# A change to a kernel

A Trainium2 kernel in raw Bass. Each change is traced through the code before it is run; then its result is given, and at the end why.

## The inputs

The reference program's inputs, by name, type and shape:

~~~text
x: float32 [8, 2048, 64]
adj: int32 [2048, 2048]
L0_gnn_W_w: float32 [64, 64]
L0_gnn_W_b: float32 [64]
L0_gnn_a: float32 [128, 2048]
L1_gnn_Wh: float32 [4, 64, 64]
L1_gnn_bh: float32 [4, 64]
L1_gnn_Wo: float32 [64, 256]
L1_gnn_bo: float32 [64]
L1_gnn_gamma: float32 [64]
L1_gnn_beta: float32 [64]
~~~

## The kernel

This version passes the check below. Parts that the changes do not touch are left out, as marked.

~~~python
from contextlib import ExitStack, contextmanager
import concourse.bass as bass
from concourse import mybir
ALU = mybir.AluOpType
ACT = mybir.ActivationFunctionType
AX = mybir.AxisListType
F32 = mybir.dt.float32
F16 = mybir.dt.float16
BF16 = mybir.dt.bfloat16
I32 = mybir.dt.int32
U32 = mybir.dt.uint32
P = 128
B, N, D = 8, 2048, 64
H = 4
NT = N // P
BD = B * D
BANK = 512
# ... lines 18 to 20 left out
LAYER1 = B * H
INSTANCES = LAYER1 + B
OPERAND_DMAS = 6
G = 4
UNITS = B * NT // G
# ... lines 26 to 29 left out
def build(nc, x, adj, w0, b0, a, wh, bh, wo, bo, gamma, beta, out):
    ctx = ExitStack()
    with ctx:
        def sb(name, shape, dt):
            return ctx.enter_context(nc.sbuf_tensor(name, shape, dt))
# ... lines 35 to 37 left out
        def sem(name):
            if name not in made:
                made[name] = ctx.enter_context(nc.semaphore(name))
            return made[name]
        hT_d = dram("hT_d", [INSTANCES * P, N], F16)
        h_d = dram("h_d", [P, INSTANCES, NT * P], F16)
        z_d = dram("z_d", [P, LAYER1, NT * D], F32)
# ... lines 45 to 49 left out
        ident_h = sb("ident_h", [P, P], F16)
# ... lines 51 to 63 left out
        scores = sb("scores", [P, 2, N], F32)
        probs = sb("probs", [P, 2, N], F32)
        probsT = sb("probsT", [P, 2, 2, 4, BANK], F16)
        probsT_hi, probsT_lo = probsT[:, 0], probsT[:, 1]
        mask_slot = sb("mask_slot", [P, 2, N], BF16)
        outs = sb("outs", [P, 2, NT * D], F32)
# ... lines 70 to 92 left out
        ps = ctx.enter_context(nc.psum_tensor("ps", [P, 8, BANK], F32))
# ... lines 94 to 96 left out
        def attention(first, last, eng, step, peeled=2):
            def apart(instance, parity, tiles, fresh):
                for t in tiles:
# ... lines 100 to 103 left out
                    step((instance - LAYER1) * NT + t, t % 2, instance, t, parity, tile)
            def head(instance, parity, fresh=False):
                apart(instance, parity, range(2), fresh)
            def body(instance, parity, fresh=False):
                apart(instance, parity, range(2, peeled), fresh)
                with strided(eng, peeled, NT, 2) as t:
                    for u in range(2):
                        step((instance - LAYER1) * NT + t + u, u, instance, t + u, parity, lambda lag: (parity, t + u - lag))
# ... lines 112 to 114 left out
            with strided(eng, first, last - 2, 2) as i:
# ... lines 116 to 119 left out
            for t in range(NT, NT + 3):
                step((last - 1 - LAYER1) * NT + t, t % 2, last - 1, None, 1, lambda lag: (1, t - lag) if t - lag < NT else None)
        def unrolled(eng, step):
            def run(i, p, fresh=False):
                for t in range(NT):
# ... lines 125 to 128 left out
                    step(i * NT + t, i, t, p, back)
# ... lines 130 to 132 left out
            with nc.Fori(0, LAYER1 // 2 - 2, engines=(eng.engine,), hint_back_edge=True) as r:
                run(r * 2 + 3, 1)
                run(r * 2 + 4, 0)
            run(LAYER1 - 1, 1)
            for t in range(NT, NT + FLUSH):
                step((LAYER1 - 1) * NT + t, LAYER1, t, 0, lambda lag: (LAYER1 - 1, 1, t - lag) if t - lag < NT else None)
        @contextmanager
        def strided(eng, first, end, by):
            with eng.Fori(first // by, end // by) as i:
                yield i * by
        def col(ap, i, w=1):
            return ap[:, i * w:(i + 1) * w] if isinstance(i, int) else ap[:, bass.ts(i, w)]
        def gate(eng, name):
            eng.sem_inc(sem(f"{name}_gate"), 1)
        def since(eng, s, n):
            if not (isinstance(n, int) and n <= 0):
                eng.wait_ge(s, n)
        def stage16(buffer, u, at, n):
            return buffer[:, u, at // 2:(at + n) // 2].bitcast(F16)
        def x_parts(u):
# ... lines 153 to 168 stand in the diff
            return stage16(probs, u, H * G * P, H * G * P)
        def banks16(bank, n):
            return ps[:, bank:bank + n, :].rearrange("p a n -> p (a n)").bitcast(F16)
        def outs_free(eng, instance):
            since(eng, sem("outs_taken"), instance - LAYER1 - 1)
        def units(eng, step):
            step(0, 0)
            step(1, 1)
            with strided(eng, 2, UNITS - 2, 2) as k:
                for u in range(2):
                    step(k + u, u)
            step(UNITS - 2, 0)
            step(UNITS - 1, 1)
        def within(k):
            return not isinstance(k, int) or 0 <= k < UNITS
        ones16 = k_both[:, 1, 0:P]
        TURN_BANK = (4, 5, 6, 5)
        def high_bank(half):
            return ps[:, 4 + half, :].bitcast(BF16)
        def turns(g, u):
            return (g - u) * 8 + 16
        def out_slot(tt):
            return ps[:, 6 + tt // 4 % 2, tt % 4 * D:(tt % 4 + 1) * D]
        def value_sum(u):
            return scores[:, u, N // 2:N]
        def value_parts(u):
            return outs[:, u, :].bitcast(F16)
        def products(u):
# ... lines 197 to 204 stand in the diff
            return col(xs, c, HALF)
        def half_out(b, half):
            return out[b].rearrange("(p t) c -> p (t c)", t=NT)[:, half * HALF:(half + 1) * HALF]
        def finish(eng, c, u, half, name):
            last = name == "last"
            n = 1 if last else c + 1
            x1 = half_x1(c)
            y = outs[:, u, half * HALF:(half + 1) * HALF]
# ... lines 213 to 221 left out
            def then(instruction):
                steps.append(1)
                instruction.then_inc(sem(f"{name}_step"), 1)
                eng.wait_ge(sem(f"{name}_step"), len(steps) if last else c * FINISH_STEPS + len(steps))
                gate(eng, name)
            def signal(what, instruction, n):
                instruction.then_inc(sem(f"{name}_{what}"), 1)
                eng.wait_ge(sem(f"{name}_{what}"), n)
                gate(eng, name)
            def total(v, k):
                if last:
                    then(eng.tensor_reduce(stats[:, k, :], grid(v), AX.X, ALU.add))
                    return
                w, v, s = D // 2, grid(v), grid(squares)
                while w:
                    o = s[:, :, 0:w] if w > 1 else stats[:, k, :].rearrange("p (t o) -> p t o", o=1)
                    then(eng.tensor_tensor(o, v[:, :, 0:w], v[:, :, w:2 * w], ALU.add))
                    v, w = s, w // 2
            def centred(v, k):
                total(v, 0)
                then(eng.tensor_scalar(stats[:, 0, :], stats[:, 0, :], -1.0 / D, 0.0, ALU.mult, ALU.add))
                then(eng.tensor_tensor(grid(v), grid(v), over_features(stats[:, 0, :]), ALU.add))
                then(eng.tensor_tensor(squares, v, v, ALU.mult))
                total(squares, 1)
                var = eng.tensor_scalar(stats[:, 1, :], stats[:, 1, :], 1.0 / D, EPS, ALU.mult, ALU.add)
                if last:
                    signal("var", var, k + 1)
                    eng.wait_ge(sem("last_rstd"), k + 1)
                else:
                    then(var)
                    then(eng.tensor_tensor(stats[:, 2, :], stats[:, 1, :], half_neg[:, 0:NT // 2], ALU.pow))
            then(eng.tensor_tensor(grid(y), grid(y), over_features(inverses), ALU.mult))
            then(eng.tensor_tensor(grid(y), grid(y), row(1), ALU.add))
            then(eng.tensor_scalar(squares, y, 0.0, -0.8, ALU.min, ALU.mult))
            then(eng.tensor_tensor(y, y, squares, ALU.add))
            centred(y, 0)
            then(eng.tensor_tensor(grid(y), grid(y), over_features(stats[:, 2, :]), ALU.mult))
            then(eng.tensor_tensor(grid(y), grid(y), row(2), ALU.mult))
            then(eng.tensor_tensor(grid(y), grid(y), row(3), ALU.add))
            then(eng.tensor_tensor(x1, x1, y, ALU.add))
            if half == 1 and not last:
                eng.sem_inc(sem("outs_taken"), 1)
# ... lines 264 to 267 left out
        def _(sp):
# ... lines 269 to 275 left out
            sp.dma_start(bh_rows[:, :, :].rearrange("p h d -> p (h d)"),
                         bh.rearrange("h d -> (h d)").rearrange("(o n) -> o n", o=1).to_broadcast([P, H * D])).then_inc(sem("weights_loaded"), 16)
# ... lines 278 to 280 left out
            def load_adj(t, u):
                sp.dma_start(adj_slot[:, u, :],
                             adj.rearrange("(p t) m -> p (t m)", t=NT)[:, bass.ts(t, N)]).then_inc(sem(f"adj_loaded{u}"), 16)
# ... lines 284 to 295 left out
            with sp.Fori(0, B) as b:
                for j in range(NT // G):
# ... lines 298 to 300 left out
                    sp.dma_start(h_d[:, bass.ts(b, H), j * G * P:(j + 1) * G * P],
                                 value_parts(u).rearrange("p (h n) -> p h n", h=H)).then_inc(sem(f"h_stored{u}"), 16)
                    sp.wait_ge(sem("p1_hT_a"), k + 1)
                    sp.wait_ge(sem("p1_hT_b"), k + 1)
                    sp.dma_start(hT_d[bass.ts(b, H * P), j * G * P:(j + 1) * G * P].rearrange("(h q) n -> q h n", h=H),
                                 hT_parts(u).rearrange("p (h n) -> p h n", h=H)).then_inc(sem(f"hT_stored{u}"), 16)
            for u in range(2):
                sp.wait_ge(sem(f"h_stored{u}"), 8 * UNITS)
                sp.wait_ge(sem(f"hT_stored{u}"), 8 * UNITS)
            def load_part(i, parity, k):
                s = sem(f"operands{parity}")
                if k == 5:
                    sp.dma_start(v_parts[:, parity, :], h_d[:, i, :] if isinstance(i, int) else h_d[:, bass.ds(i, 1), :]).then_inc(s, 16)
                    return
                to, half, part, rows_ = ((q_head, 0, 0, D), (q_tail, 0, 1, D), (k_both, 0, 0, P), (q_head, 1, 0, D), (q_tail, 1, 1, D))[k]
                at = i * P + part * D
                sp.dma_start(to[half * D:half * D + rows_, parity, :],
                             hT_d[at:at + rows_, :] if isinstance(i, int) else hT_d[bass.ds(at, rows_), :]).then_inc(s, 16)
            for i in range(2):
                for k in range(OPERAND_DMAS):
                    load_part(i, i, k)
            def step(g, u, instance, t, parity, tile):
                if t is None:
                    return
                if not (isinstance(g, int) and g == 0):
                    sp.wait_ge(sem("l2_masked1"), g)
                    gate(sp, "sp")
                sp.dma_start(mask_slot[:, 1 - u, :], col(mask, (t + 1) % NT, N)).then_inc(sem(f"mask_staged{1 - u}"), 16)
                k = t - 2 if isinstance(t, int) else OPERAND_DMAS
                if 0 <= k < OPERAND_DMAS and more(instance):
                    if k == 0:
                        sp.wait_ge(sem("l2_weighed"), (instance - LAYER1) * NT)
                        gate(sp, "sp")
                    load_part(instance + 1, 1 - parity, k)
            def more(instance):
                return not isinstance(instance, int) or instance not in (0, LAYER1 - 1, LAYER1, INSTANCES - 1)
            def store_z(i, p):
                sp.wait_ge(sem("out_copied"), i * 4 + 4)
                gate(sp, "sp")
                sp.dma_start(z_d[:, i, :] if isinstance(i, int) else z_d[:, bass.ds(i, 1), :], outs[:, p, :]).then_inc(sem(f"z_stored{p}"), 16)
            def layer1_step(g, i, t, p, back):
                u = t % 2
                for half in range(2):
                    if back(2):
                        sp.wait_ge(sem(f"low{half}"), g - 1)
                        gate(sp, "sp")
                        if half == 0:
                            since(sp, sem("weighed"), g - 3)
                            gate(sp, "sp")
                        w = slice(half * N // 2, (half + 1) * N // 2)
                        sp.dma_start_transpose(lowT[:, u, w].rearrange("p (c q) -> p c q", q=P), low[:, u, w]).then_inc(sem(f"low_turned{half}{u}"), 16)
                k = t - 3
                if 0 <= k < OPERAND_DMAS and not (isinstance(i, int) and i in (0, LAYER1 - 1, LAYER1)):
                    if k == 0:
                        sp.wait_ge(sem("high_weighed"), i * NT)
                        gate(sp, "sp")
                        sp.wait_ge(sem("weighed"), i * NT)
                        gate(sp, "sp")
# ... lines 359 to 398 stand in the diff
            sp.wait_ge(sem("last_done"), 1)
            sp.dma_start(half_out(B - 1, 1), half_x1(2 * B - 1)).then_inc(sem("last_stored"), 16)
            sp.wait_ge(sem("last_stored"), 16)
        @block.gpsimd
        def _(pool):
            pool.memset(ident[:, :], 0.0).then_inc(sem("pool_const"), 1)
            pool.memset(node_on[:, :], 1.0).then_inc(sem("pool_const"), 1)
            pool.memset(half_neg[:, :], -0.5).then_inc(sem("pool_const"), 1)
# ... lines 407 to 414 left out
            pool.tensor_copy(ident_h[:, :], ident[:, :]).then_inc(sem("pool_const"), 1)
            pool.wait_ge(sem("x_loaded"), 16 * B)
            with strided(pool, 0, NT, 2) as t:
                for u in range(2):
                    pool.wait_ge(sem("xT"), t + u)
                    gate(pool, "pool")
                    pool.tensor_copy(pair(work[:, u, :]), x_btc[:, :, t + u, :]).then_inc(sem("x_staged"), 1)
            with strided(pool, 0, NT, 2) as i:
                for v in range(2):
                    w = slice(v * B, (v + 1) * B)
                    pool.wait_ge(sem("a_var"), i + v + 1)
                    gate(pool, "pool")
                    pool.tensor_tensor(small[:, 3, w], small[:, 2, w], half_neg[:, 0:B], ALU.pow).then_inc(sem("a_rstd"), 1)
            pool.wait_ge(sem("x1_done"), NT)
            def part_step(k, u):
                since(pool, sem("p1_xT"), k - 1)
                gate(pool, "pool")
# ... lines 432 to 434 left out
                gate(pool, "pool")
                pool.tensor_tensor(x_parts(u)[:, :, 1, :], x1, x_parts(u)[:, :, 0, :], ALU.subtract).then_inc(sem("x1_lo"), 1)
            def value_step(k, u):
                pool.wait_ge(sem("p1_value"), k + 1)
                gate(pool, "pool")
                since(pool, sem(f"h_stored{u}"), stores(k, u))
                gate(pool, "pool")
                v = value_sum(u).rearrange("p (s h d) -> p s h d", s=G, h=H)
                pool.tensor_copy(by_tiles(value_parts(u), 0), v).then_inc(sem("p1_value_hi"), 1)
                pool.wait_ge(sem("p1_value_hi"), k + 1)
                gate(pool, "pool")
                pool.tensor_tensor(by_tiles(value_parts(u), 1), v, by_tiles(value_parts(u), 0), ALU.subtract).then_inc(sem("p1_value_lo"), 1)
            def p1_step(k, u):
                part_step(k, u)
                if within(k - 2):
                    value_step(k - 2, u)
            units(pool, p1_step)
            value_step(UNITS - 2, 0)
            value_step(UNITS - 1, 1)
            def layer1_step(g, i, t, p, back):
                u = 1 - t % 2
                if back(1):
                    pool.wait_ge(sem("exp_done"), g)
                    gate(pool, "pool")
                    for half in range(2):
                        if back(3):
                            pool.wait_ge(sem(f"low_turned{half}{u}"), turns(g - 3, u))
                            gate(pool, "pool")
# ... lines 463 to 473 stand in the diff
                pool.wait_ge(sem("l2_inverse"), b * NT + (half + 1) * (NT // 2))
                gate(pool, "pool")
                finish(pool, c, u, half, "f")
                pool.dma_start(half_out(b, half), half_x1(c)).then_inc(sem("out_stored"), 16)
            with strided(pool, 0, B - 2, 2) as b:
                for u in range(2):
                    for half in range(2):
                        half_batch(b + u, u, half)
            half_batch(B - 2, 0, 0)
            half_batch(B - 2, 0, 1)
            half_batch(B - 1, 1, 0)
# ... lines 485 to 487 left out
            pool.wait_ge(sem("out_stored"), 16 * (2 * B - 1))
        @block.tensor
        def _(pe):
            pe.wait_ge(sem("pool_const"), 7)
            pe.wait_ge(sem("weights_loaded"), 16 * 9)
            pe.transpose(ps[0:D, 0, 0:D], w_nat[0:D, 0:D], ident[0:D, 0:D])
            for k in range(2):
                pe.transpose(ps[0:D, 0, D + k * P:D + (k + 1) * P], w_nat[:, D + k * D:D + (k + 1) * D], ident[:, :])
            for k in range(H):
                last = pe.transpose(ps[0:D, 1, k * D:(k + 1) * D], w_nat[0:D, 3 * D + k * D:3 * D + (k + 1) * D], ident[0:D, 0:D])
            last.then_inc(sem("weights_turned"), 1)
            for q in range(4):
                for j in range(4):
                    last = pe.transpose(ps[:, 2 + q, j * P:(j + 1) * P],
# ... lines 502 to 505 left out
            with strided(pe, 0, NT, 2) as t:
                for u in range(2):
                    pe.wait_ge(sem("x_staged"), t + u + 1)
                    for k in range(4):
                        last = pe.transpose(ps[:, 4 + u, k * P:(k + 1) * P], work[:, u, k * P:(k + 1) * P], ident[:, :])
# ... lines 511 to 513 left out
                    for k in range(4):
                        last = pe.matmul(ps[:, 6 + u, k * P:(k + 1) * P], work2[:, u, k * P:(k + 1) * P], w0T2[:, :], start=True, stop=True)
# ... lines 516 to 519 left out
            for t in range(NT):
                pe.matmul(ps[:, 4, :], ones16, h_hi[:, t * BD:(t + 1) * BD], start=(t == 0), stop=False)
                last = pe.matmul(ps[:, 4, :], ones16, h_lo[:, t * BD:(t + 1) * BD], start=False, stop=(t == NT - 1))
# ... lines 523 to 572 left out
            def step(g, u, instance, t, parity, tile):
# ... lines 574 to 600 left out
                if t is not None:
                    if isinstance(t, int) and t == 0:
                        pe.wait_ge(sem(f"operands{parity}"), (instance - parity) * (8 * OPERAND_DMAS) + 16 * OPERAND_DMAS)
# ... lines 604 to 625 left out
            def layer1_step(g, i, t, p, back):
# ... lines 627 to 629 left out
                if live and t == 0:
                    pe.wait_ge(sem(f"operands{p}"), (i - p) * (8 * OPERAND_DMAS) + 16 * OPERAND_DMAS)
                if back(4):
                    old, held, tt = back(4)
                    for c in range(NT):
                        if c % 8 == 0:
                            pe.wait_ge(sem(f"low_turned{c // 8}{u}"), turns(g - 4, u))
# ... lines 637 to 639 left out
                for half in range(2):
                    if live:
                        since(pe, sem(f"masked{half}"), g)
                        for b in (2 * half, 2 * half + 1):
                            w = slice(b * BANK, (b + 1) * BANK)
                            pe.matmul(ps[:, b, :], k_both[:, p, t * P:(t + 1) * P], q_head[:, p, w], start=True, stop=False)
                            scored = pe.matmul(ps[:, b, :], k_both[:, p, t * P:(t + 1) * P], q_tail[:, p, w], start=False, stop=True)
                        scored.then_inc(sem(f"scores{half}"), 1)
# ... lines 648 to 655 left out
                if back(3):
                    old, held, tt = back(3)
                    if tt % 4 == 0:
                        since(pe, sem("out_copied"), old * 4 + tt // 4 - 1)
                    for c in range(NT):
                        if c % 8 == 0:
                            pe.wait_ge(sem(f"high_copied{c // 8}"), g - 2)
                        w = highT[:, 1 - u, c * P:(c + 1) * P]
                        pe.matmul(out_slot(tt), w, v_parts[:, held, c * P:c * P + D], start=(c == 0), stop=False)
# ... lines 665 to 684 stand in the diff
                for s in range(G):
                    for h in range(H):
                        for part in range(2):
                            last = pe.matmul(ps[:, 4 + u, s * D:(s + 1) * D], zT_parts(u)[:, (h * G + s) * P:(h * G + s + 1) * P],
                                             w16[:, 1, part, h * D:(h + 1) * D],
# ... lines 690 to 700 stand in the diff
        def _(act):
            act.wait_ge(sem("a_turned"), 4)
            for q in range(4):
                act.copy(aT[:, 4 * q:4 * q + 4, :], ps[:, 2 + q, :].rearrange("p (j n) -> p j n", j=4)).then_inc(sem("a_copied"), 1)
            with strided(act, 0, NT, 2) as t:
                for u in range(2):
                    act.wait_ge(sem("xT"), t + u + 1)
                    act.wait_ge(sem("h_ready"), t + u)
                    act.copy(work2[:, u, :], ps[:, 4 + u, :]).then_inc(sem("xT_copied"), 1)
                    act.wait_ge(sem("h32"), t + u + 1)
                    act.activation(h_hi[:, bass.ts(t + u, BD)], h32[:, u * BD:(u + 1) * BD], ACT.Copy,
                                   scale=node_on[:, bass.ds(t + u, 1)]).then_inc(sem("hi_made"), 1)
            act.wait_ge(sem("hsum_ready"), 1)
            act.copy(hsum[:, :], ps[:, 4, :]).then_inc(sem("hsum_copied"), 1)
# ... lines 715 to 718 left out
            def copy_xT(k, u):
                act.wait_ge(sem("p1_xT"), k + 1)
                since(act, sem("p1_h"), k - 1)
                act.copy(xT_parts(u), banks16(u, 1)[:, 0:G * P]).then_inc(sem("p1_xT_copied"), 1)
            def copy_hT(k, u):
                act.wait_ge(sem("p1_hT"), k + 1)
                since(act, sem(f"hT_stored{u}"), stores(k, u))
                act.copy(hT_parts(u)[:, 0:2 * G * P], banks16(6, 1)).then_inc(sem("p1_hT_a"), 1)
            def p1_step(k, u):
                act.wait_ge(sem("p1_h"), k + 1)
                since(act, sem("p1_hT"), k - 1)
                since(act, sem(f"h_stored{u}"), stores(k, u))
                act.copy(by_tiles(h_parts(u), 0), products(u)).then_inc(sem("p1_hi"), 1)
                if within(k + 1):
                    copy_xT(k + 1, 1 - u)
                if within(k - 1):
                    copy_hT(k - 1, 1 - u)
            copy_xT(0, 0)
            units(act, p1_step)
            copy_hT(UNITS - 1, 1)
            def step(g, u, instance, t, parity, tile):
                if isinstance(t, int) and t == 2:
                    outs_free(act, instance)
                if tile(1):
                    old, tt = tile(1)
                    act.wait_ge(sem("l2_masked1"), g)
                    since(act, sem("l2_turned3"), g - 2)
                    act.activation(probs[:, 1 - u, :], scores[:, 1 - u, :], ACT.Exp, bias=neg_max[:, 1 - u:2 - u], scale=-1.0,
                                   accum_out=col(row_sum[:, old], tt)).then_inc(sem("l2_exp_done"), 1)
                def head(q, slot, n):
                    act.wait_ge(sem(f"l2_turned{q}"), n)
                    act.activation(probsT_hi[:, slot, q, :], ps[:, TURN_BANK[q], :], ACT.Copy, scale=SCALE).then_inc(sem(f"l2_part_hi{q}"), 1)
                if tile(2):
                    head(3, u, g - 1)
                if tile(1):
                    head(0, 1 - u, g)
                if tile(3):
                    old, tt = tile(3)
                    act.wait_ge(sem("l2_weighed"), g - 2)
                    act.activation(col(outs[:, old], tt, D), ps[:, 7, 0:D], ACT.Copy, scale=1.0 / SCALE).then_inc(sem("l2_out_copied"), 1)
                if tile(1):
                    head(1, 1 - u, g)
                    head(2, 1 - u, g)
            def layer1_step(g, i, t, p, back):
                u = t % 2
                if back(1):
# ... lines 765 to 768 left out
                    act.activation(probs[:, 1 - u, :], scores[:, 1 - u, :], ACT.Exp, bias=shifted_max[:, 1 - u:2 - u], scale=-1.0,
                                   accum_out=row_sum[:, held, tt:tt + 1]).then_inc(sem("exp_done"), 1)
                if back(2):
                    since(act, sem("high_weighed"), g - 3)
                    act.wait_ge(sem("turned1"), g - 1)
                    act.copy(highT[:, u, N // 2:N], high_bank(1)).then_inc(sem("high_copied1"), 1)
            unrolled(act, layer1_step)
            def copy_zT(k, u):
# ... lines 777 to 806 stand in the diff
            dve.sem_inc(sem("neigh_free"), 8)
            dve.wait_ge(sem("weights_loaded"), 16 * 9)
            dve.memset(ones16, 1.0).then_inc(sem("ones_made"), 1)
            dve.wait_ge(sem("weights_turned"), 1)
            dve.wait_ge(sem("w0T2_cleared"), 1)
            for k in range(2):
                dve.tensor_copy(w0T2[k * D:(k + 1) * D, k * D:(k + 1) * D], ps[0:D, 0, 0:D]).then_inc(sem("weights_copied"), 1)
            for k, wT in enumerate((ps[0:D, 0, D:D + H * D], ps[0:D, 1, 0:H * D])):
# ... lines 815 to 818 left out
                for half in range(2):
                    w = slice(half * D, (half + 1) * D)
                    dve.tensor_tensor(w16[w, k, 1, :], wT, w16[0:D, k, 0, :], ALU.subtract).then_inc(sem("w16_lo"), 1)
            dve.wait_ge(sem("a_copied"), 4)
            b0_all = rows[:, 0:1, :].to_broadcast([P, B, D])
            with strided(dve, 0, NT, 2) as t:
                for u in range(2):
                    dve.wait_ge(sem("h_ready"), t + u + 1)
                    hv = pair(h32[:, u * BD:(u + 1) * BD])
                    dve.tensor_tensor(hv, pair(ps[:, 6 + u, :]), b0_all, ALU.add).then_inc(sem("h32"), 1)
                    dve.wait_ge(sem("h32"), t + u + 1)
                    prod = pair(h32[:, 2 * BD:3 * BD])
                    dve.tensor_tensor(prod, hv, aT[:, bass.ds(t + u, 1), 0:D].to_broadcast([P, B, D]), ALU.mult).then_inc(sem("s1_prod"), 1)
# ... lines 832 to 835 left out
                    dve.scalar_tensor_tensor(h_lo[:, bass.ts(t + u, BD)], h32[:, u * BD:(u + 1) * BD], node_on[:, bass.ds(t + u, 1)],
                                             h_hi[:, bass.ts(t + u, BD)], ALU.mult, ALU.subtract).then_inc(sem("lo_made"), 1)
                    dve.wait_ge(sem(f"adj_loaded{u}"), t * 8 + 16)
                    dve.tensor_scalar(mask[:, bass.ts(t + u, N)].rearrange("p (t q) -> p t q", t=NT),
                                      adj_slot[:, u, :].rearrange("p (q t) -> p t q", t=NT), 0.0, None, ALU.is_gt).then_inc(sem("mask_made"), 1)
            dve.wait_ge(sem("hsum_copied"), 1)
            def over(ap):
                return ap.rearrange("p (b o) -> p b o", o=1).to_broadcast([P, B, D])
            with strided(dve, 0, NT, 8) as i0:
                for j in range(0, 8, 2):
                    if j % 4 == 0:
                        dve.wait_ge(sem("neigh_ready"), i0 // 4 + j // 4 + 1)
                    both = [(v, i0 + j + v, a_work[v], small[:, :, v * B:(v + 1) * B]) for v in range(2)]
                    for v, i, w, sm in both:
                        dve.tensor_tensor(pair(w[:, 0, :]), pair(ps[:, j + v, :]), aT[:, bass.ds(i, 1), D:P].to_broadcast([P, B, D]),
                                          ALU.mult).then_inc(sem("neigh_free"), 1)
# ... lines 852 to 857 left out
                    for v, i, w, sm in both:
                        dve.wait_ge(sem("s_sum"), i + 1)
                        dve.tensor_scalar(sm[:, 1, :], sm[:, 1, :], node_on[:, bass.ds(i, 1)], None, ALU.mult).then_inc(sem("s_made"), 1)
                    for v, i, w, sm in both:
                        dve.wait_ge(sem("s_made"), i + 1)
                        dve.tensor_tensor(pair(w[:, 0, :]), pair(hsum[:, :]), over(sm[:, 1, :]), ALU.mult).then_inc(sem("hp"), 1)
                    for v, i, w, sm in both:
                        dve.wait_ge(sem("hp"), i + 1)
                        dve.scalar_tensor_tensor(w[:, 1, :], w[:, 0, :], 0.01, w[:, 0, :], ALU.mult, ALU.max).then_inc(sem("hp_leaky"), 1)
# ... lines 867 to 872 left out
                    for v, i, w, sm in both:
                        dve.wait_ge(sem("a_mean"), i + 1)
                        dve.scalar_tensor_tensor(pair(w[:, 2, :]), over(sm[:, 0, :]), -1.0 / D, pair(w[:, 1, :]),
                                                 ALU.mult, ALU.add).then_inc(sem("a_centred"), 1)
# ... lines 877 to 879 left out
                    for v, i, w, sm in both:
                        dve.wait_ge(sem("a_ssq"), i + 1)
                        dve.tensor_scalar(sm[:, 2, :], sm[:, 2, :], 1.0 / D, EPS, ALU.mult, ALU.add).then_inc(sem("a_var"), 1)
                    for v, i, w, sm in both:
                        dve.wait_ge(sem("a_rstd"), i + 1)
                        dve.wait_ge(sem("a_centred"), i + 1)
                        dve.tensor_tensor(x_btc[:, :, i, :], pair(w[:, 2, :]), over(sm[:, 3, :]), ALU.mult).then_inc(sem("x1_done"), 1)
            with dve.Fori(0, NT) as t:
# ... lines 888 to 891 left out
                dve.tensor_scalar(m, m, -1.0, MASKED_SCORE, ALU.add, ALU.mult).then_inc(sem("mask_ready"), 1)
            def copy_hT(k, u):
                dve.wait_ge(sem("p1_hT"), k + 1)
                since(dve, sem(f"hT_stored{u}"), stores(k, u))
                dve.tensor_copy(hT_parts(u)[:, 2 * G * P:4 * G * P], banks16(7, 1)).then_inc(sem("p1_hT_b"), 1)
            def p1_step(k, u):
# ... lines 898 to 902 left out
                dve.tensor_tensor(by_tiles(h_parts(u), 1), products(u), by_tiles(h_parts(u), 0), ALU.subtract).then_inc(sem("p1_lo"), 1)
# ... lines 904 to 907 left out
            def step(g, u, instance, t, parity, tile):
                def masked(c):
                    dve.wait_ge(sem(f"l2_scores{c}"), g + 1)
                    if c == 1:
                        dve.wait_ge(sem("l2_masked0"), g + 1)
                    w = slice(c * 2 * BANK, (c + 1) * 2 * BANK)
                    if c == 0:
                        dve.wait_ge(sem(f"mask_staged{u}"), (g - u) * 8 + 16)
                        since(dve, sem("l2_exp_done"), g - 1)
                    gate(dve, "dve")
                    start = 3.0e38 if c == 0 else neg_max0[:, u:u + 1]
                    dve.tensor_tensor_reduce(scores[:, u, w], ps[:, 2 * c:2 * c + 2, :].rearrange("p a n -> p (a n)"), mask_slot[:, u, w],
                                             -1.0, start, ALU.add, ALU.min,
                                             (neg_max0 if c == 0 else neg_max)[:, u:u + 1]).then_inc(sem(f"l2_masked{c}"), 1)
                def remainder(q, slot, n):
                    dve.wait_ge(sem(f"l2_part_hi{q}"), n)
                    dve.scalar_tensor_tensor(probsT_lo[:, slot, q, :], ps[:, TURN_BANK[q], :], SCALE, probsT_hi[:, slot, q, :],
                                             ALU.mult, ALU.subtract).then_inc(sem(f"l2_part_lo{q}"), 1)
                if t is not None:
                    masked(0)
                if tile(2):
                    remainder(3, u, g - 1)
                if t is not None:
                    masked(1)
                if tile(1):
                    for q in range(3):
                        remainder(q, 1 - u, g)
                if isinstance(t, int) and t == 1:
                    outs_free(dve, instance)
                if tile(1):
                    new, tt = tile(1)
                    dve.wait_ge(sem("l2_exp_done"), g)
                    dve.reciprocal(col(row_inv[:, new], tt), col(row_sum[:, new], tt)).then_inc(sem("l2_inverse"), 1)
            def layer1_step(g, i, t, p, back):
                u = t % 2
                for c in range(2):
                    if t < NT:
                        dve.wait_ge(sem(f"scores{c}"), g + 1)
# ... lines 946 to 949 left out
                        gate(dve, "dve")
                        w = slice(c * 2 * BANK, (c + 1) * 2 * BANK)
                        start = 3.0e38 if c == 0 else neg_max0[:, u:u + 1]
                        dve.tensor_tensor_reduce(scores[:, u, w], ps[:, 2 * c:2 * c + 2, :].rearrange("p a n -> p (a n)"),
# ... lines 954 to 966 left out
                if back(4) and back(4)[2] % 4 == 3:
# ... lines 968 to 971 left out
                    if k == 0:
                        since(dve, sem(f"z_stored{held}"), (old - held) * 8)
                    dve.tensor_tensor(outs[:, held, k * 4 * D:(k + 1) * 4 * D].rearrange("p (t d) -> p t d", d=D),
                                      ps[:, 6 + k % 2, 0:4 * D].rearrange("p (t d) -> p t d", d=D),
                                      row_inv[:, held, k * 4:(k + 1) * 4].rearrange("p (t o) -> p t o", o=1).to_broadcast([P, 4, D]),
                                      ALU.mult).then_inc(sem("out_copied"), 1)
            dve.wait_ge(sem("mask_ready"), NT)
            unrolled(dve, layer1_step)
            def copy_zT(k, u):
# ... lines 981 to 1001 stand in the diff
            dve.wait_ge(sem("f_done"), 2 * B - 1)
            finish(dve, 2 * B - 1, 1, 1, "last")
_INS = ['x', 'adj', 'L0_gnn_W_w', 'L0_gnn_W_b', 'L0_gnn_a', 'L1_gnn_Wh', 'L1_gnn_bh', 'L1_gnn_Wo', 'L1_gnn_bo',
        'L1_gnn_gamma', 'L1_gnn_beta']
def kernel(**inputs):
    import numpy as _np
    import concourse.bacc as _bacc
# ... lines 1009 to 1016 left out
    args.append(nc.dram_tensor("out_0", (B, N, D), F32, kind="ExternalOutput").ap())
# ... lines 1018 to 1020 left out
~~~

## The check

Each version is built for the chip and then run in the instruction-level simulator with its race detector on. The run must end, and the outputs must be finite and agree with the reference within bounds. A version can fail by a data race, a semaphore race, a deadlock, NaN or inf, wrong values, a read of memory that it has not written, or a refusal by the build. The simulator fills memory that was never written with NaN and refuses most reads of bytes that still belong to an earlier tile. The race detector takes semaphore waits and drains, with what follows from them, as order. Queue order serves between TensorE's matmuls and transposes, except in the row-tile case below; on another engine it does not order a compute instruction's write after an earlier compute instruction's read, whatever the distance. It also counts as data races, when nothing orders them, two engines on one PSUM bank and 32-partition quadrant, reads included; two matmuls from different row tiles of one tiling mode into one bank and quadrant; and two Pool instructions in which different Q7 cores both read or both write the same 16 partitions, the cores being counted from each operand's start partition. A wait on an engine's compute instruction covers its earlier compute instructions. Most reads of SBUF or PSUM bytes last written under another tensor's name are refused, padding included.

## Change 1, to the kernel above

~~~diff
--- before.py
+++ after.py
@@ -153,16 +153,30 @@
             return stage16(scores, u, 0, G * P).rearrange("p (s k c) -> p s k c", s=G, k=2)
         def xT_parts(u):
             return stage16(scores, u, G * P, G * P)
-        def z_in(u):
-            return outs[:, u, :]
-        def z_split(u, part):
-            return stage16(scores, u, 0, H * G * P).rearrange("p (c k d) -> p c k d", k=2, d=D)[:, :, part, :]
-        def z_parts(u):
-            return stage16(scores, u, 0, H * G * P)
-        def z_columns(u):
-            return z_in(u).rearrange("p (c d) -> p c d", d=D)
+        def z_in(w):
+            return (outs[:, 0, :], mask_slot[:, 0, :].bitcast(F32), mask_slot[:, 1, :].bitcast(F32), outs[:, 1, :])[w]
+        def z_parts(w):
+            return stage16(scores, w // 2, w % 2 * H * G * P, H * G * P)
+        def z_split(w, part):
+            return z_parts(w).rearrange("p (c k d) -> p c k d", k=2, d=D)[:, :, part, :]
+        def z_columns(w):
+            return z_in(w).rearrange("p (c d) -> p c d", d=D)
         def zT_parts(u):
-            return stage16(scores, u, H * G * P // 2 * 2, H * G * P)
+            return stage16(probs, u, 0, H * G * P)
+        def h2_parts(u):
+            return probsT_hi[:, u, 0, :]
+        def h2_part(u, part):
+            return h2_parts(u).rearrange("p (s k d) -> p s k d", s=G, k=2)[:, :, part, :]
+        def h2T_parts(u):
+            return probsT_hi[:, u, 1, :]
+        def quads(eng, step):
+            for w in range(4):
+                step(w, w, 0)
+            with nc.Fori(1, B - 1, engines=(eng.engine,), hint_back_edge=True) as b:
+                for w in range(4):
+                    step(b * 4 + w, w, b)
+            for w in range(4):
+                step((B - 1) * 4 + w, w, B - 1)
         def h_parts(u):
             return stage16(probs, u, 0, H * G * P)
         def hT_parts(u):
@@ -197,8 +211,6 @@
             return ps[:, 2 + 2 * u:4 + 2 * u, :].rearrange("p a n -> p (a n)").rearrange("p (s h d) -> p s h d", s=G, h=H)
         def by_tiles(parts, part):
             return parts.rearrange("p (h s k d) -> p s h k d", h=H, s=G, k=2)[:, :, :, part, :]
-        def tile_part(u, part):
-            return h_parts(u)[:, 0:G * P].rearrange("p (s k d) -> p s k d", s=G, k=2)[:, :, part, :]
         def stores(k, u):
             return (k - u) * 8
         def half_x1(c):
@@ -359,40 +371,59 @@
                     load_part(i + 1, 1 - p, k)
                 if t == 10 and not (isinstance(i, int) and i == 0):
                     store_z(i - 1, 1 - p)
+            def load_z(b, w):
+                sp.dma_start(z_in(w).rearrange("p (h n) -> p h n", h=H),
+                             z_d[:, b * H:(b + 1) * H, w * G * D:(w + 1) * G * D] if isinstance(b, int) else
+                             z_d[:, bass.ts(b, H), w * G * D:(w + 1) * G * D]).then_inc(sem(f"z_in{w}"), 16)
+            def store_h2(b, w):
+                sp.wait_ge(sem("p2_lo"), b * 4 + w + 1)
+                gate(sp, "sp")
+                sp.dma_start(h_d[:, LAYER1 + b, w * G * P:(w + 1) * G * P] if isinstance(b, int) else
+                             h_d[:, bass.ds(b + LAYER1, 1), w * G * P:(w + 1) * G * P],
+                             h2_parts(w % 2)).then_inc(sem(f"h2_stored{w % 2}"), 16)
+            def store_h2T(b, w):
+                sp.wait_ge(sem("p2_hT"), b * 4 + w + 1)
+                gate(sp, "sp")
+                sp.dma_start(hT_d[(LAYER1 + b) * P:(LAYER1 + b + 1) * P, w * G * P:(w + 1) * G * P] if isinstance(b, int) else
+                             hT_d[bass.ts(b + LAYER1, P), w * G * P:(w + 1) * G * P],
+                             h2T_parts(w % 2)).then_inc(sem(f"h2T_stored{w % 2}"), 16)
+            def p2_step(k, w, b):
+                if within(k + 4):
+                    sp.wait_ge(sem("p2_zlo"), k + 1)
+                    gate(sp, "sp")
+                    load_z(b + 1, w)
+                if within(k - 3):
+                    store_h2T(b if w == 3 else b - 1, (w + 1) % 4)
+                if within(k - 2):
+                    store_h2(b if w >= 2 else b - 1, (w + 2) % 4)
             unrolled(sp, layer1_step)
+            for b in range(4):
+                sp.wait_ge(sem(f"z_stored{b % 2}"), 16 * (b // 2 + 1))
+            load_z(0, 0)
             store_z(LAYER1 - 1, 1)
             for u in range(2):
+                for half in range(2):
+                    sp.wait_ge(sem(f"low_turned{half}{u}"), turns(LAYER1 * NT - 2 + u, u))
+            load_z(0, 1)
+            load_z(0, 2)
+            for u in range(2):
                 sp.wait_ge(sem(f"z_stored{u}"), 8 * LAYER1)
-            def load_z(b, j):
-                sp.dma_start(z_in(j % 2).rearrange("p (h n) -> p h n", h=H),
-                             z_d[:, b * H:(b + 1) * H, j * G * D:(j + 1) * G * D] if isinstance(b, int) else
-                             z_d[:, bass.ts(b, H), j * G * D:(j + 1) * G * D]).then_inc(sem(f"z_in{j % 2}"), 16)
-            load_z(0, 0)
-            load_z(0, 1)
-            def serve_units(b, last):
-                for j in range(NT // G):
-                    u = j % 2
-                    k = b * (NT // G) + j
-                    if not (last and j >= 2):
-                        sp.wait_ge(sem("p2_zlo"), k + 1)
-                        load_z(b + j // 2, (j + 2) % (NT // G))
-                    sp.wait_ge(sem("p2_lo"), k + 1)
-                    sp.dma_start(h_d[:, LAYER1 + b, j * G * P:(j + 1) * G * P] if isinstance(b, int) else
-                                 h_d[:, bass.ds(b + LAYER1, 1), j * G * P:(j + 1) * G * P],
-                                 h_parts(u)[:, 0:G * P]).then_inc(sem(f"h2_stored{u}"), 16)
-                    sp.wait_ge(sem("p2_hT"), k + 1)
-                    sp.dma_start(hT_d[(LAYER1 + b) * P:(LAYER1 + b + 1) * P, j * G * P:(j + 1) * G * P] if isinstance(b, int) else
-                                 hT_d[bass.ts(b + LAYER1, P), j * G * P:(j + 1) * G * P],
-                                 hT_parts(u)[:, 0:G * P]).then_inc(sem(f"h2T_stored{u}"), 16)
-            with sp.Fori(0, B - 1) as b:
-                serve_units(b, False)
-            serve_units(B - 1, True)
+            load_z(0, 3)
+            quads(sp, p2_step)
+            for u in range(2):
+                sp.wait_ge(sem(f"h2_stored{u}"), 8 * UNITS - 16 * (1 - u))
+                sp.wait_ge(sem(f"h2T_stored{u}"), 8 * UNITS - 16)
+            store_h2T(B - 1, 1)
+            store_h2(B - 1, 2)
+            store_h2T(B - 1, 2)
+            store_h2(B - 1, 3)
+            store_h2T(B - 1, 3)
+            for i in range(2):
+                for k in range(OPERAND_DMAS):
+                    load_part(LAYER1 + i, i, k)
             for u in range(2):
                 sp.wait_ge(sem(f"h2_stored{u}"), 8 * UNITS)
                 sp.wait_ge(sem(f"h2T_stored{u}"), 8 * UNITS)
-            for i in range(2):
-                for k in range(OPERAND_DMAS):
-                    load_part(LAYER1 + i, i, k)
             sp.dma_start(mask_slot[:, 0, :], mask[:, 0:N]).then_inc(sem("mask_staged0"), 16)
             attention(LAYER1, INSTANCES, sp, step, 2 + OPERAND_DMAS)
             sp.wait_ge(sem("mask_staged0"), 16 * (B * NT // 2 + 1))
@@ -463,11 +494,11 @@
                         w = slice(half * N // 2, (half + 1) * N // 2)
                         pool.tensor_tensor(low[:, u, w], probs[:, u, w], high[:, u, w], ALU.subtract).then_inc(sem(f"low{half}"), 1)
             unrolled(pool, layer1_step)
-            def p2_step(k, u):
+            def p2_step(k, w, b):
                 pool.wait_ge(sem("p2_zhi"), k + 1)
                 gate(pool, "pool")
-                pool.tensor_tensor(z_split(u, 1), z_columns(u), z_split(u, 0), ALU.subtract).then_inc(sem("p2_zlo"), 1)
-            units(pool, p2_step)
+                pool.tensor_tensor(z_split(w, 1), z_columns(w), z_split(w, 0), ALU.subtract).then_inc(sem("p2_zlo"), 1)
+            quads(pool, p2_step)
             def half_batch(b, u, half):
                 c = 2 * b + half
                 pool.wait_ge(sem("l2_out_copied"), b * NT + (half + 1) * (NT // 2))
@@ -665,20 +696,22 @@
                         added = pe.matmul(out_slot(tt), w, v_parts[:, held, c * P + D:(c + 1) * P], start=False, stop=False)
                     added.then_inc(sem("high_weighed"), 1)
             unrolled(pe, layer1_step)
-            def turn_z(k, u):
+            def turn_z(k, w):
+                u = w % 2
                 pe.wait_ge(sem("p2_zlo"), k + 1)
                 since(pe, sem("p2_zT_a"), k - 1)
                 since(pe, sem("p2_zT_b"), k - 1)
                 for c in range(H * G):
-                    last = pe.transpose(banks16(2 * u, 2)[:, c * P:(c + 1) * P], z_parts(u)[:, c * P:(c + 1) * P], ident_h[:, :])
+                    last = pe.transpose(banks16(2 * u, 2)[:, c * P:(c + 1) * P], z_parts(w)[:, c * P:(c + 1) * P], ident_h[:, :])
                 last.then_inc(sem("p2_zT"), 1)
             def turn_h2(k, u):
                 pe.wait_ge(sem("p2_lo"), k + 1)
                 since(pe, sem("p2_hT"), k - 1)
                 for s in range(G):
-                    last = pe.transpose(banks16(6 + u, 1)[:, s * P:(s + 1) * P], h_parts(u)[:, s * P:(s + 1) * P], ident_h[:, :])
+                    last = pe.transpose(banks16(6 + u, 1)[:, s * P:(s + 1) * P], h2_parts(u)[:, s * P:(s + 1) * P], ident_h[:, :])
                 last.then_inc(sem("p2_turned"), 1)
-            def p2_step(k, u):
+            def p2_step(k, w, b):
+                u = w % 2
                 pe.wait_ge(sem("p2_zT_a"), k + 1)
                 pe.wait_ge(sem("p2_zT_b"), k + 1)
                 since(pe, sem("p2_lo"), k - 1)
@@ -690,11 +723,11 @@
                                              start=(h == 0 and part == 0), stop=(h == H - 1 and part == 1))
                 last.then_inc(sem("p2_h"), 1)
                 if within(k + 1):
-                    turn_z(k + 1, 1 - u)
+                    turn_z(k + 1, (w + 1) % 4)
                 if within(k - 1):
                     turn_h2(k - 1, 1 - u)
             turn_z(0, 0)
-            units(pe, p2_step)
+            quads(pe, p2_step)
             turn_h2(UNITS - 1, 1)
             attention(LAYER1, INSTANCES, pe, step, 4)
         @block.scalar
@@ -777,30 +810,24 @@
                 act.wait_ge(sem("p2_zT"), k + 1)
                 since(act, sem("p2_h"), k - 1)
                 act.copy(zT_parts(u)[:, 0:2 * G * P], banks16(2 * u, 1)).then_inc(sem("p2_zT_a"), 1)
-            def p2_step(k, u):
+            def head_z(k, w):
+                act.wait_ge(sem("p2_leaky"), k + 1)
+                since(act, sem("p2_zT"), k - 3)
+                act.copy(z_split(w, 0), z_columns(w)).then_inc(sem("p2_zhi"), 1)
+            def p2_step(k, w, b):
+                u = w % 2
+                if within(k + 3):
+                    head_z(k + 3, (w + 3) % 4)
                 act.wait_ge(sem("p2_h"), k + 1)
                 since(act, sem("p2_turned"), k - 1)
                 since(act, sem(f"h2_stored{u}"), stores(k, u))
-                act.copy(tile_part(u, 0), ps[:, 4 + u, 0:G * D].rearrange("p (s d) -> p s d", s=G)).then_inc(sem("p2_hi"), 1)
+                act.copy(h2_part(u, 0), ps[:, 4 + u, 0:G * D].rearrange("p (s d) -> p s d", s=G)).then_inc(sem("p2_hi"), 1)
                 if within(k + 1):
                     copy_zT(k + 1, 1 - u)
-                if within(k - 1):
-                    copy_h2T(k - 1, 1 - u)
-                if within(k + 2):
-                    head_z(k + 2, u)
-            def copy_h2T(k, u):
-                act.wait_ge(sem("p2_turned"), k + 1)
-                since(act, sem(f"h2T_stored{u}"), stores(k, u))
-                act.copy(hT_parts(u)[:, 0:G * P], banks16(6 + u, 1)[:, 0:G * P]).then_inc(sem("p2_hT"), 1)
-            def head_z(k, u):
-                act.wait_ge(sem("p2_leaky"), k + 1)
-                since(act, sem("p2_zT"), k - 1)
-                act.copy(z_split(u, 0), z_columns(u)).then_inc(sem("p2_zhi"), 1)
-            head_z(0, 0)
+            for w in range(3):
+                head_z(w, w)
             copy_zT(0, 0)
-            head_z(1, 1)
-            units(act, p2_step)
-            copy_h2T(UNITS - 1, 1)
+            quads(act, p2_step)
             attention(LAYER1, INSTANCES, act, step, 4)
         @block.vector
         def _(dve):
@@ -981,21 +1008,29 @@
                 dve.wait_ge(sem("p2_zT"), k + 1)
                 since(dve, sem("p2_h"), k - 1)
                 dve.tensor_copy(zT_parts(u)[:, 2 * G * P:4 * G * P], banks16(2 * u + 1, 1)).then_inc(sem("p2_zT_b"), 1)
-            def p2_step(k, u):
+            def copy_h2T(k, u):
+                dve.wait_ge(sem("p2_turned"), k + 1)
+                since(dve, sem(f"h2T_stored{u}"), stores(k, u))
+                dve.tensor_copy(h2T_parts(u), banks16(6 + u, 1)[:, 0:G * P]).then_inc(sem("p2_hT"), 1)
+            def leaky_z(k, w):
+                dve.wait_ge(sem(f"z_in{w}"), (k - w) * 4 + 16)
+                dve.scalar_tensor_tensor(z_in(w), z_in(w), 0.2, z_in(w), ALU.mult, ALU.max).then_inc(sem("p2_leaky"), 1)
+            def p2_step(k, w, b):
+                u = w % 2
+                if within(k + 4):
+                    leaky_z(k + 4, w)
                 dve.wait_ge(sem("p2_hi"), k + 1)
-                dve.tensor_tensor(tile_part(u, 1), ps[:, 4 + u, 0:G * D].rearrange("p (s d) -> p s d", s=G), tile_part(u, 0),
+                dve.tensor_tensor(h2_part(u, 1), ps[:, 4 + u, 0:G * D].rearrange("p (s d) -> p s d", s=G), h2_part(u, 0),
                                   ALU.subtract).then_inc(sem("p2_lo"), 1)
                 if within(k + 1):
                     copy_zT(k + 1, 1 - u)
-                if within(k + 2):
-                    leaky_z(k + 2, u)
-            def leaky_z(k, u):
-                dve.wait_ge(sem(f"z_in{u}"), (k - u) * 8 + 16)
-                dve.scalar_tensor_tensor(z_in(u), z_in(u), 0.2, z_in(u), ALU.mult, ALU.max).then_inc(sem("p2_leaky"), 1)
-            leaky_z(0, 0)
-            leaky_z(1, 1)
+                if within(k - 1):
+                    copy_h2T(k - 1, 1 - u)
+            for w in range(4):
+                leaky_z(w, w)
             copy_zT(0, 0)
-            units(dve, p2_step)
+            quads(dve, p2_step)
+            copy_h2T(UNITS - 1, 1)
             attention(LAYER1, INSTANCES, dve, step)
             dve.wait_ge(sem("l2_out_copied"), B * NT)
             dve.wait_ge(sem("l2_inverse"), B * NT)
~~~

### Trace

1. The diff in order.
   - Helpers: `z_in(w)` becomes four slots over `outs` and `mask_slot`. `z_parts(w)` uses four half slots of `scores`. `zT_parts` moves to `probs`. `h2_parts` and `h2T_parts` move to `probsT_hi`. `quads` replaces `units` in phase two.
   - `tile_part` is removed.
   - SP: `load_z`, `store_h2`, `store_h2T`, a new `p2_step`, a new prologue (`z_stored*`, `low_turned*`), and a new tail with `h2_stored*`, `h2T_stored*` and operand loads.
   - Pool: `p2_step` takes the slot w.
   - PE: `turn_z`, `turn_h2` and `p2_step` use the new slots, in banks 0 to 3, 4+u and 6+u.
   - ACT: `head_z` runs three units ahead, and `copy_h2T` is gone.
   - DVE: `leaky_z` runs four ahead, and `copy_h2T` is added.

2. Shapes. `outs[:, 0, :]` is 1024 fp32, or 4096 bytes. `mask_slot[:, 0, :]` is 2048 bf16, or 4096 bytes, which bitcasts to 1024 fp32. A load brings H * G * D = 1024 fp32, so it fits. `z_parts(w)` is 2048 fp16 at `w % 2 * 2048` in a `scores` row of 4096 fp16: w = 3 ends at 4096, inside. `h2_parts(u)` is `probsT_hi[:, u, 0, :]`, 512 fp16 = G * P. The operands are legal for their engines: Pool touches only SBUF, and the PSUM reads are on ACT, DVE.

3. `quads` trips. The first four are k = 0..3 with b = 0, the loop runs b = 1..6 with k = 4..27, and the last four are k = 28..31. UNITS = 8 * 16 // 4 = 32, so all units appear once.

4. SP `load_z` thresholds. Unit k+4 is loaded into slot w after `p2_zlo` >= k+1. The Pool subtract k read `z_columns(w)`, and it itself followed `p2_zhi` k+1, which is ACT's read of the same slot. Both readers are covered. DVE waits `z_in{w}` at (k - w) * 4 + 16: k = 4, w = 0 gives 32, the second load. At k = 31, w = 3 it is 128, the eighth. The counts match.

5. Do the `scores` slots get overwritten early? `head_z(k)` waits `p2_zT` >= k-3, the transpose of unit k-4, the last reader of that slot. Pool's subtract k-4 precedes that transpose through `p2_zlo`. That closes it. For `zT_parts(u)` in `probs`, `copy_zT` waits `p2_h` >= k-1, which means that unit k-2's matmul is done.

6. SP prologue. Is `mask_slot` free before `load_z(0, 1)`? SP waits `low_turned{half}{u}` at `turns(510 + u, u)` = 510 * 8 + 16 = 4096, which is 256 transposes of 16 each per parity, all of them. What shares these bytes in layer one is in left-out lines.

7. Is `outs[:, 0, :]` free before `load_z(0, 0)`? The loop waits `z_stored0` >= 16 and 32, and `z_stored1` >= 16 and 32. That covers the DRAM rows of instances 0 to 3. The DMA `store_z(30, 0)`, issued at t = 10 of instance 31, reads `outs[:, 0, :]` and takes `z_stored0` from 240 to 256. DVE's wait for instance 31 is on `z_stored1`. No printed line before `load_z(0, 0)` waits for `z_stored0` >= 256; that wait comes after it. The Trainium skill's DMA page says completion is not FIFO per issuing engine, and that only the completion semaphore gives order. Many later steps and transposes lie between, so a lag is unlikely in time, yet the order is not made by a semaphore on that store. This stays open as a possible race, depending on how the detector treats DMAs of one queue.

8. SP steady stores. In `p2_step` at k, `store_h2T` handles unit k-3: with w = 3 the index is b, 0, which is 4b = k-3; with w = 0 it is b-1, 1, which is 4b-3. `store_h2` handles unit k-2: w = 2 gives b, 0; w = 1 gives b-1, 3. Both are right. The waits `p2_lo` >= unit+1 and `p2_hT` >= unit+1 are satisfiable: `p2_lo` for k-2 needs only `load_z` already issued, and `p2_hT` for unit k-3 is made in DVE's step k-2.

9. ACT waits `h2_stored{u}` at `stores(k, u)` = (k - u) * 8. Unit 2 needs 16 (the store of unit 0, issued in SP step 2). Does SP step 2 depend on ACT's unit 2? SP step 2 first waits `p2_zlo` >= 3, made from `head_z(2)`, issued in ACT's prologue. No cycle. In the middle, SP step 10 waits `p2_zlo` >= 11, made from `head_z(10)`, which ACT issues at the head of its step 7. Unit 10 on ACT needs `h2_stored0` >= 80, the store of unit 8, issued in SP step 10. This closes too.

10. SP tail, the counts at the end of `quads`. The last step is k = 31: `store_h2T` reaches unit 28, and `store_h2` reaches unit 29. The issued `store_h2` DMAs are units 0..29: even units 0, 2, ..., 28 are 15, so `h2_stored0` = 240; odd units 1, 3, ..., 29 are 15, so `h2_stored1` = 240. The issued `store_h2T` DMAs are units 0..28: even 15 gives 240, odd 1..27 are 14, giving 224.

11. The next lines are `sp.wait_ge(sem(f"h2_stored{u}"), 8 * UNITS - 16 * (1 - u))` and `sp.wait_ge(sem(f"h2T_stored{u}"), 8 * UNITS - 16)`. With 8 * UNITS = 256: for u = 0 these are 240 and 240, both reachable. For u = 1 they are 256 and 240, against ceilings of 240 and 224. Could something else raise `h2_stored1`? The only increments are in `store_h2`, on SP. The missing one is `store_h2(B - 1, 3)`, unit 31, which SP issues only after this wait. A bias in the semaphore is excluded, because `stores(k, u)` gives 16 for unit 2 after one store, and the final full wait is 256 for 16 stores.

12. The stall in full: SP blocks at `h2_stored1` >= 256 with the value at 240. The other engines finish phase two where they can, then PE waits for `operands0` in `attention`, which SP never loads. `h2T_stored1` >= 240 against 224 would block next in the same way.

13. Weighing: the tail wait is certain on every schedule, since SP waits for its own later DMA. The early `load_z(0, 0)` against the store of instance 30 comes sooner but depends on whether DMA queue order is credited. The forecast is a hang, with a data race as the second possibility.

Verdict before the run: it deadlocks (chance of passing: 3 in 100).

### Result

The version deadlocked.

~~~text
DeadlockException: Deadlock detected!
simulate(): machine quiescent with 52 timeline(s) still parked — deadlock:
  core 0 I-1343: parked on SemWait { wait: SyncWait { sync_type: semaphore, id: 139, ant_name: Some("h2_stored1"), wait_mode: sem_ge_imm, wait_value: Some(256), wait_reg: None }, receive_overhead_ns: 0 }
  core 0 I-13551: parked on SemWait { wait: SyncWait { sync_type: semaphore, id: 116, ant_name: Some("operands0"), wait_mode: sem_ge_imm, wait_value: Some(1632), wait_reg: None }, receive_overhead_ns: 29 }
~~~

## Trying a fix

Steps 10 and 11 found it: SP parks on `h2_stored1` at 256 with 240 issued, so `operands0` never reaches PE's 1632. Both tail waits must match the issued stores: 240 and 240, then 240 and 224. Step 7's open doubt about the store of instance 30 is closed by a wait for `z_stored0` at 256.

~~~diff
--- before.py
+++ after.py
@@ -400,4 +400,5 @@
             for b in range(4):
                 sp.wait_ge(sem(f"z_stored{b % 2}"), 16 * (b // 2 + 1))
+            sp.wait_ge(sem("z_stored0"), 8 * LAYER1)
             load_z(0, 0)
             store_z(LAYER1 - 1, 1)
@@ -412,6 +413,6 @@
             quads(sp, p2_step)
             for u in range(2):
-                sp.wait_ge(sem(f"h2_stored{u}"), 8 * UNITS - 16 * (1 - u))
-                sp.wait_ge(sem(f"h2T_stored{u}"), 8 * UNITS - 16)
+                sp.wait_ge(sem(f"h2_stored{u}"), 8 * UNITS - 16)
+                sp.wait_ge(sem(f"h2T_stored{u}"), 8 * UNITS - 16 * (1 + u))
             store_h2T(B - 1, 1)
             store_h2(B - 1, 2)
~~~

Each tail wait now equals what SP has issued before it, so the last five stores and the operand loads can follow, and the stores that the loads read are complete. The added `z_stored0` wait is reachable, since instance 30's store is issued inside the layer-one loop. The remaining risk is a race over bytes shared in left-out allocations, which the deadlock may have hidden; a pass is more likely than not. Chance of passing: 84 in 100.

The patched version passed the check.

The run confirms that the waits at 240, 240, 240 and 224 end the hang; the patched version was not run on a chip. "must match" goes too far: against this hang a threshold need only not exceed what has been issued. The `z_stored0` wait at 256 is a wait which the deadlock did not need.

## Why change 1 failed

An engine cannot pass a wait that only its own later DMA can satisfy. The rule comes from the code: SP issues in program order.

Before the change, `serve_units` issued both stores of every unit, the last one included, before the full waits. The change let the stores lag by two and three units and put a drain in front of the last five. A chip would hang as well.

The trace in hindsight. The forecast was right. Steps 10 and 11 decided it, and their counts hold. Step 8 has one false phrase: "`p2_lo` for k-2 needs only `load_z` already issued". ACT's `p2_hi` for unit k-2 also waits for the `h2` store of unit k-4, which SP issues in its step k-4+2 = k-2, before the store of unit k-2 in its step k, so no cycle follows. Step 6 leaves the sharers of the `mask_slot` bytes to left-out lines. On the race doubt in step 7: the failing run, in which SP had issued both DMAs before it parked, reported only the deadlock, and the patched version puts a semaphore wait between the two DMAs. Within one ring a later packet's write comes after an earlier packet's read, while queue order alone orders nothing across engines, so by queue order alone the doubt turns on how the packets of the two DMAs are spread.

To carry over. When stores lag the loop, by however many units, count the DMAs issued per semaphore parity before each drain wait at the loop's tail, and compare that with the threshold, separately for each stream and each u.
